# A change to a kernel

A Trainium2 kernel in Tile for eight cores. Each change is traced through the code before it is run; then its result is given, and at the end why.

## The inputs

From the reference program:

~~~python
kernel_name = 'mk_xattn_ffn_d1_seqx_r4_1ec210'
~~~

The reference program's inputs, by name, type and shape, before any split over the cores:

~~~text
x: bfloat16 [4, 512, 512]
ctx_512: bfloat16 [4, 1601, 128]
L0_xattn_Wq: bfloat16 [2048, 512]
L0_xattn_w_kc_q: bfloat16 [16, 128, 384]
L0_xattn_w_kc_kv: bfloat16 [16, 128, 128]
L0_xattn_W_qr: bfloat16 [16, 384, 64]
L0_xattn_W_kr: bfloat16 [16, 128, 64]
L0_xattn_Wo: bfloat16 [512, 2048]
L0_ffn_router_w: bfloat16 [512, 8]
L0_ffn_router_b: bfloat16 [8]
L0_ffn_expert_w: bfloat16 [8, 512, 512]
L0_ffn_expert_b: bfloat16 [8, 512]
L0_ffn_proj_w: bfloat16 [512, 512]
L0_ffn_proj_b: bfloat16 [512]
L0_ffn_norm_w: bfloat16 [512]
~~~

## The kernel

This version passes the check below.

~~~python
from contextlib import ExitStack
import ml_dtypes
import numpy as np
import concourse.bass as bass
from concourse import mybir
BF = mybir.dt.bfloat16
F32 = mybir.dt.float32
U32 = mybir.dt.uint32
ACT = mybir.ActivationFunctionType
ALU = mybir.AluOpType
PSUM = bass.MemoryType.PSUM
H, KD, DC, CQ, R = 16, 128, 128, 384, 64
D, L, E = 512, 1601, 8
NT = 13
LAST = L - 12 * 128
def input_shard_spec():
    return {}
def _tables():
    bf = ml_dtypes.bfloat16
    inv = (1.0 / 10000.0 ** (np.arange(0, CQ, 2, dtype=np.float32) / CQ)).astype(np.float32)
    f = np.arange(512, dtype=np.float32)[:, None] * inv[None, :]
    sin = np.repeat(np.sin(f), 2, axis=-1)
    cos = np.repeat(np.cos(f), 2, axis=-1)
    half = CQ // 2
    sgn = np.concatenate([sin[:, half:], -sin[:, :half]], axis=1)
    qt = np.stack([cos.T.reshape(128, 3, 512), sgn.T.reshape(128, 3, 512)], axis=2)
    inv = (1.0 / 10000.0 ** (np.arange(0, DC, 2, dtype=np.float32) / DC)).astype(np.float32)
    f = np.arange(NT * 128, dtype=np.float32)[:, None] * inv[None, :]
    sin = np.repeat(np.sin(f), 2, axis=-1)
    cos = np.repeat(np.cos(f), 2, axis=-1)
    ss = np.concatenate([-sin[:, : DC // 2], sin[:, DC // 2 :]], axis=1)
    head = np.stack([cos[:1536].reshape(128, 12, DC), ss[:1536].reshape(128, 12, DC)], axis=1)
    tail = np.stack([cos[1536:], ss[1536:]], axis=1)[:, :, None, :]
    kt = np.concatenate([head, tail], axis=2)
    sel = np.zeros((128, E, 128), np.float32)
    for e in range(E):
        sel[e, e, :] = 1.0
    return np.ascontiguousarray(qt).astype(bf), np.ascontiguousarray(kt).astype(bf), sel.astype(bf)
def kernel(tc, ins, outs):
    nc = tc.nc
    qt_np, kt_np, sel_np = _tables()
    qtab_d = nc.inline_tensor(qt_np, name="qtab")
    ktab_d = nc.inline_tensor(kt_np, name="ktab")
    sel_d = nc.inline_tensor(sel_np, name="bsel")
    idb_d = nc.inline_tensor(np.eye(128).astype(ml_dtypes.bfloat16), name="idb")
    idf_d = nc.inline_tensor(np.eye(128).astype(np.float32), name="idf")
    iota_d = nc.inline_tensor(np.tile(np.arange(E, dtype=np.float32), (128, 1)), name="iota")
    x_d = ins["x"][:, :, :].flatten_outer_dims()
    ctx_d = ins["ctx_512"]
    wq_d = ins["L0_xattn_Wq"]
    wkcq_d = ins["L0_xattn_w_kc_q"]
    wkckv_d = ins["L0_xattn_w_kc_kv"]
    wqr_v = ins["L0_xattn_W_qr"][:, :, :].rearrange("h (p c) r -> p h (c r)", c=3)
    wkr_d = ins["L0_xattn_W_kr"]
    wo_d = ins["L0_xattn_Wo"]
    ovw = outs[0][:, :, :].flatten_outer_dims().rearrange("(r t p) f -> t p r f", t=2, p=128)
    pid = nc.sync.partition_id()
    batch = pid // 2
    top = ExitStack()
    with top:
        const = top.enter_context(tc.tile_pool(name="const", bufs=1))
        work = top.enter_context(tc.tile_pool(name="work", bufs=2))
        pbuf = top.enter_context(tc.tile_pool(name="pbuf", bufs=2))
        ff = top.enter_context(tc.tile_pool(name="ff", bufs=1))
        at = top.enter_context(tc.tile_pool(name="at", bufs=2))
        psS = top.enter_context(tc.tile_pool(name="psS", bufs=2, space=PSUM))
        psO = top.enter_context(tc.tile_pool(name="psO", bufs=2, space=PSUM))
        phP = ExitStack()
        psP = phP.enter_context(tc.tile_pool(name="psP", bufs=2, space=PSUM))
        pp = phP.enter_context(tc.tile_pool(name="pp", bufs=1))
        pw = phP.enter_context(tc.tile_pool(name="pw", bufs=2))
        x_t = const.tile([128, 2, D], BF, name="x_t")
        nc.sync.dma_start(x_t[:], x_d[bass.ds(pid * 256, 256), :].rearrange("(t p) n -> p t n", p=128))
        idb = const.tile([128, 128], BF, name="idb_t")
        nc.sync.dma_start(idb[:], idb_d[:, :])
        wkr = pp.tile([128, H, R], BF, name="wkr")
        qtab = pp.tile([128, 3, 2, 256], BF, name="qtab_t")
        kv_raw = pp.tile([128, NT, DC], BF, name="kv_raw")
        ktab = pp.tile([128, 2, NT, DC], BF, name="ktab_t")
        wqT, wkcq, wqr, wqrR = {}, {}, {}, {}
        def load_q(g):
            wqT[g] = pp.tile([128, 4, 512], BF, name="wqT", bufs=3)
            nc.sync.dma_start_transpose(wqT[g][:], wq_d[g * 512 : (g + 1) * 512, :])
            wkcq[g] = pp.tile([128, 4, CQ], BF, name="wkcq", bufs=3)
            nc.sync.dma_start(wkcq[g][:], wkcq_d[g * 4 : g * 4 + 4, :, :].rearrange("h k q -> k h q"))
        def load_r(g):
            wqr[g] = pp.tile([128, 4, 3 * R], BF, name="wqr", bufs=3)
            nc.sync.dma_start(wqr[g][:], wqr_v[:, 4 * g : 4 * g + 4, :])
        def rot(g):
            wqrR[g] = pp.tile([128, 4, 3 * R], BF, name="wqrR", bufs=3)
            src = wqr_v[:, 4 * g : 4 * g + 4, :]
            nc.sync.dma_start(wqrR[g][0:64], src[64:128])
            nc.sync.dma_start(wqrR[g][64:128], src[0:64])
        load_q(0)
        nc.sync.dma_start(qtab[:], qtab_d[:, :, :, bass.ds((pid % 2) * 256, 256)])
        nc.sync.dma_start(
            kv_raw[:, 0:12, :], ctx_d[bass.ds(batch, 1), 0:1536, :].rearrange("b (p t) d -> p (b t) d", p=128)
        )
        nc.sync.dma_start(kv_raw[0:LAST, 12, :], ctx_d[bass.ds(batch, 1), 1536:L, :].rearrange("b l d -> (b l) d"))
        nc.sync.dma_start(ktab[:], ktab_d[:, :, :, :])
        nc.sync.dma_start(wkr[:], wkr_d[:, :, :].rearrange("h d r -> d h r"))
        load_r(0)
        rot(0)
        for g in range(1, 3):
            load_q(g)
            load_r(g)
            rot(g)
        wkvT = const.tile([128, H * KD], BF, name="wkvT")
        nc.sync.dma_start_transpose(wkvT[:], wkckv_d[:, :, :].flatten_outer_dims())
        load_q(3)
        load_r(3)
        rot(3)
        woT = const.tile([128, H, D], BF, name="woT")
        for g in range(4):
            nc.sync.dma_start_transpose(woT[:, 4 * g : 4 * g + 4, :], wo_d[:, g * 512 : g * 512 + 512])
        ew = ff.tile([128, E, 4, D], BF, name="ew")
        for e in range(E):
            nc.sync.dma_start(ew[:, e], ins["L0_ffn_expert_w"][e, :, :].rearrange("(c p) f -> p c f", p=128))
        pwt = ff.tile([128, 4, D], BF, name="pwt")
        nc.sync.dma_start(pwt[:], ins["L0_ffn_proj_w"][:, :].rearrange("(c p) f -> p c f", p=128))
        sel = ff.tile([128, E, 128], BF, name="sel")
        nc.sync.dma_start(sel[:], sel_d[:, :, :])
        eb = ff.tile([128, D], BF, name="eb")
        nc.gpsimd.memset(eb[:], 0.0)
        nc.sync.dma_start(eb[0:E], ins["L0_ffn_expert_b"][:, :])
        rwb = ff.tile([128, 4, E], BF, name="rwb")
        nc.sync.dma_start(rwb[:], ins["L0_ffn_router_w"][:, :].rearrange("(c p) e -> p c e", p=128))
        rbb = ff.tile([128, E], BF, name="rbb")
        nc.sync.dma_start(rbb[:], ins["L0_ffn_router_b"][:].unsqueeze(0).broadcast_to([128, E]))
        prb = ff.tile([128, D], BF, name="prb")
        nc.sync.dma_start(prb[:], ins["L0_ffn_proj_b"][:].unsqueeze(0).broadcast_to([128, D]))
        nwb = ff.tile([128, D], BF, name="nwb")
        nc.sync.dma_start(nwb[:], ins["L0_ffn_norm_w"][:].unsqueeze(0).broadcast_to([128, D]))
        idf = ff.tile([128, 128], F32, name="idf_t")
        nc.sync.dma_start(idf[:], idf_d[:, :])
        iota = ff.tile([128, E], F32, name="iota_t")
        nc.sync.dma_start(iota[:], iota_d[:, :])
        neghalf = const.tile([128, 2], F32, name="neghalf")
        nc.gpsimd.memset(neghalf[:], -0.5)
        econst = const.tile([128, 1], F32, name="econst")
        nc.gpsimd.memset(econst[:], float(np.e))
        warm = const.tile([128, 1], F32, name="warm")
        nc.scalar.activation(warm[:], neghalf[:, 0:1], ACT.Exp)
        def rstd_of(var_ap, eps, n, tag):
            ve = work.tile([128, n], F32, name=tag + "_ve")
            nc.vector.tensor_scalar(ve[:], var_ap, eps, None, ALU.add)
            rs = work.tile([128, n], F32, name=tag + "_rs")
            nc.gpsimd.tensor_tensor(rs[:], ve[:], neghalf[:, 0:n], ALU.pow)
            return rs
        xn = pp.tile([128, 2, D], BF, name="xn")
        mv = work.tile([128, 2, 2], F32, name="mv1")
        for t in range(2):
            st = work.tile([128, 6], F32, name="st1")
            nc.vector.bn_stats(st[:], x_t[:, t, :])
            nc.vector.bn_aggr(mv[:, t, :], st[:])
        xnT = pp.tile([128, 4, 256], BF, name="xnT")
        for t in range(2):
            rs1 = rstd_of(mv[:, t, 1:2], 1e-5, 1, f"ln1{t}")
            nc.vector.tensor_scalar(xn[:, t, :], x_t[:, t, :], mv[:, t, 0:1], rs1[:], ALU.subtract, ALU.mult)
            pxt = psO.tile([128, 4, 128], BF, name="pxt", tag="O")
            for cc in range(4):
                nc.tensor.transpose(pxt[:, cc, :], xn[:, t, cc * 128 : cc * 128 + 128], idb[:])
            dst = xnT[:, :, t * 128 : t * 128 + 128]
            if t == 0:
                nc.scalar.copy(dst, pxt[:])
            else:
                nc.vector.tensor_copy(dst, pxt[:])
        kv = const.tile([128, NT, 130], BF, name="kv")
        nc.gpsimd.memset(kv[:, :, 128:130], 1.0)
        kvT = const.tile([128, NT * 128], BF, name="kvT")
        wkrT = pp.tile([128, 8, 128], BF, name="wkrT")
        def kv_rope():
            ra = pp.tile([128, NT, DC], BF, name="ra")
            rb = pp.tile([128, NT, DC], BF, name="rb")
            for p, t0, t1 in ((128, 0, 8), (128, 8, 12), (LAST, 12, 13)):
                s = (slice(0, p), slice(t0, t1))
                eng = nc.vector if t1 < 12 else nc.gpsimd
                eng.tensor_tensor(ra[s], kv_raw[s], ktab[0:p, 0, t0:t1, :], ALU.mult)
                eng.tensor_tensor(
                    rb[0:p, t0:t1, 0:64], kv_raw[0:p, t0:t1, 64:128], ktab[0:p, 1, t0:t1, 0:64], ALU.mult
                )
                eng.tensor_tensor(
                    rb[0:p, t0:t1, 64:128], kv_raw[0:p, t0:t1, 0:64], ktab[0:p, 1, t0:t1, 64:128], ALU.mult
                )
                eng.tensor_tensor(kv[0:p, t0:t1, 0:128], ra[s], rb[s], ALU.add)
        def kv_tr():
            for t0, t1 in ((0, 8), (8, 13)):
                pk = psO.tile([128, 1024], BF, name="pk", tag="O")
                n = 0
                for t in range(t0, t1):
                    p = 128 if t < 12 else LAST
                    nc.tensor.transpose(pk[:, n : n + p], kv[0:p, t, 0:128], idb[0:p, 0:p])
                    n += p
                nc.scalar.copy(kvT[:, t0 * 128 : t0 * 128 + n], pk[:, 0:n])
        def wkr_prep():
            pk = psO.tile([128, 1024], BF, name="pk", tag="O")
            for j in range(8):
                nc.tensor.transpose(
                    pk[:, j * 128 : j * 128 + 128], wkr[:, 2 * j : 2 * j + 2, :].rearrange("p a b -> p (a b)"), idb[:]
                )
            nc.scalar.copy(wkrT[:].rearrange("p a b -> p (a b)"), pk[:])
        qa = [const.tile([128, 2, 4, 128], BF, name=f"qa{g}") for g in range(4)]
        qTs, rps, qbs = {}, {}, {}
        def pbank(n):
            return psP.tile([128, n, 256], F32, name="pq", tag="P")
        def stage1(g):
            qTs[g] = pw.tile([128, 4, 256], BF, name="qT")
            for i0 in range(0, 4, 2):
                pq = pbank(2)
                for i in range(2):
                    for cc in range(4):
                        nc.tensor.matmul(
                            pq[:, i, :],
                            wqT[g][:, cc, (i0 + i) * 128 : (i0 + i) * 128 + 128],
                            xnT[:, cc, :],
                            start=cc == 0,
                            stop=cc == 3,
                        )
                if g == 0 or i0 == 0:
                    nc.scalar.copy(qTs[g][:, i0 : i0 + 2], pq[:])
                else:
                    nc.vector.tensor_copy(qTs[g][:, i0 : i0 + 2], pq[:])
                yield
        def stage2(g):
            rps[g] = [pw.tile([128, 2, 4, 256], BF, name="rp", bufs=5) for _ in range(3)]
            for i0 in range(0, 4, 2):
                for c in range(3):
                    pb = pbank(2)
                    for i in range(2):
                        nc.tensor.matmul(
                            pb[:, i, :], wkcq[g][:, i0 + i, c::3], qTs[g][:, i0 + i, :], start=True, stop=True
                        )
                    qb = pw.tile([128, 2, 256], BF, name="qb", bufs=3)
                    if g == 1 and c == 1:
                        nc.vector.tensor_copy(qb[:], pb[:])
                    else:
                        nc.scalar.copy(qb[:], pb[:])
                    nc.vector.tensor_tensor(
                        rps[g][c][:, :, i0 : i0 + 2],
                        qb[:].unsqueeze(1).broadcast_to([128, 2, 2, 256]),
                        qtab[:, c].unsqueeze(2).broadcast_to([128, 2, 2, 256]),
                        ALU.mult,
                    )
                    yield
        def stage3(g):
            pr = pbank(2)
            for j in range(2):
                n = 0
                for c in range(3):
                    for w, wt in enumerate((wqr, wqrR)):
                        for s in range(2):
                            nc.tensor.matmul(
                                pr[64 * s : 64 * s + 64, j, :],
                                wt[g][:, 2 * j + s, c * R : c * R + R],
                                rps[g][c][:, w, 2 * j + s, :],
                                start=n == 0,
                                stop=n == 5,
                                tile_position=(0, 64 * s),
                            )
                        n += 1
            qr = pw.tile([128, 2, 256], BF, name="qr")
            nc.vector.tensor_copy(qr[:], pr[:])
            yield
            pa = [pbank(2) for _ in range(2)]
            for j in range(2):
                for s in range(2):
                    nc.tensor.matmul(
                        pa[s][:, j, :],
                        wkrT[64 * s : 64 * s + 64, 2 * g + j, :],
                        qr[64 * s : 64 * s + 64, j, :],
                        start=True,
                        stop=True,
                    )
            for s in range(2):
                dst = qa[g][:, :, s : s + 3 : 2, :].rearrange("p t h q -> p h t q")
                src = pa[s][:].rearrange("p h (t q) -> p h t q", t=2)
                if s == 0:
                    nc.scalar.copy(dst, src)
                else:
                    nc.vector.tensor_copy(dst, src)
            yield
        ao = [None, None]
        UNITS = [(0, 0), (1, 0), (0, 1), (1, 1), (0, 2), (0, 3), (1, 2), (1, 3)]
        lTs = {}
        def scores(u):
            t, g = UNITS[u]
            mov = qa[g][:, t].rearrange("p h q -> p (h q)")
            P = pbuf.tile([128, NT, 512], BF, name="P")
            for gi in range(7):
                S = psS.tile([128, 2, 512], F32, name="S", tag="S")
                if gi < 6:
                    for k in range(2):
                        lt = 2 * gi + k
                        nc.tensor.matmul(S[:, k, :], kvT[:, lt * 128 : lt * 128 + 128], mov, start=True, stop=True)
                    nc.scalar.activation(P[:, 2 * gi : 2 * gi + 2, :], S[:], ACT.Exp)
                else:
                    nc.tensor.matmul(S[0:LAST, 0, :], kvT[:, 1536:L], mov, start=True, stop=True)
                    nc.scalar.activation(P[0:LAST, 12, :], S[0:LAST, 0, :], ACT.Exp)
                yield P
        def pv(u, P):
            t, g = UNITS[u]
            ctxn = at.tile([128, 4, 128], BF, name="ctxn")
            n = 0
            for jj in range(2):
                O = psO.tile([128, 2, 129], F32, name="O", tag="O")
                for s in range(2):
                    i = 2 * jj + s
                    for lt in range(NT):
                        p = 128 if lt < 12 else LAST
                        nc.tensor.matmul(
                            O[:, s, :],
                            P[0:p, lt, i * 128 : i * 128 + 128],
                            kv[0:p, lt, 0:129],
                            start=lt == 0,
                            stop=lt == NT - 1,
                        )
                        n += 1
                        if n % 9 == 0:
                            yield
                rz = at.tile([128, 2], F32, name="rz")
                nc.vector.reciprocal(rz[:], O[:, :, 128])
                nc.vector.tensor_tensor(
                    ctxn[:, 2 * jj : 2 * jj + 2, :],
                    O[:, :, 0:128],
                    rz[:].unsqueeze(2).broadcast_to([128, 2, 128]),
                    ALU.mult,
                )
            yield
            pt = psO.tile([128, 512], BF, name="pt", tag="O")
            for i in range(4):
                nc.tensor.transpose(pt[:, i * 128 : i * 128 + 128], ctxn[:, i, :], idb[:])
            cT = at.tile([128, 4, 128], BF, name="cT")
            nc.vector.tensor_copy(cT[:].rearrange("p a b -> p (a b)"), pt[:])
            yield
            pl = psO.tile([128, 4, 128], F32, name="pl", tag="O")
            for i in range(4):
                h = 4 * g + i
                nc.tensor.matmul(pl[:, i, :], wkvT[:, h * 128 : h * 128 + 128], cT[:, i, :], start=True, stop=True)
            lT = at.tile([128, 4, 128], BF, name="lT", bufs=8)
            nc.vector.tensor_copy(lT[:], pl[:])
            lTs[u] = lT
            yield
        wo_done = [0, 0]
        def wo(u):
            t, g = UNITS[u]
            for i in range(4):
                h = 4 * g + i
                nc.tensor.matmul(ao[t][:], lTs[u][:, i, :], woT[:, h, :], start=wo_done[t] == 0, stop=wo_done[t] == 15)
                wo_done[t] += 1
            if wo_done[t] == 16:
                ffn_pre(t)
        st_ = {}
        def ffn_pre(t):
            x1 = aw.tile([128, D], F32, name="x1")
            nc.vector.tensor_tensor(x1[:], ao[t][:], x_t[:, t, :], ALU.add)
            st = work.tile([128, 6], F32, name="st2")
            nc.vector.bn_stats(st[:], x1[:])
            mv2 = work.tile([128, 2], F32, name="mv2")
            nc.vector.bn_aggr(mv2[:], st[:])
            rs = rstd_of(mv2[:, 1:2], 1e-5, 1, "ln2")
            xn2 = aw.tile([128, D], F32, name="xn2")
            nc.vector.tensor_scalar(xn2[:], x1[:], mv2[:, 0:1], rs[:], ALU.subtract, ALU.mult)
            ptf = psO.tile([128, 4, 128], F32, name="ptf", tag="O")
            for c in range(4):
                nc.tensor.transpose(ptf[:, c, :], xn2[:, c * 128 : c * 128 + 128], idf[:])
            x2T = aw.tile([128, 4, 128], BF, name="x2T")
            nc.vector.tensor_copy(x2T[:], ptf[:])
            x2Tf = aw.tile([128, 4, 128], F32, name="x2Tf")
            nc.scalar.copy(x2Tf[:], ptf[:])
            xn2b = aw.tile([128, D], F32, name="xn2b")
            nc.gpsimd.tensor_tensor(xn2b[:], xn2[:], prb[:], ALU.add)
            plg = psO.tile([128, E], F32, name="plg", tag="O")
            for c in range(4):
                nc.tensor.matmul(plg[:], x2Tf[:, c, :], rwf[:, c, :], start=c == 0, stop=c == 3)
            lg = work.tile([128, E], F32, name="lg")
            nc.vector.tensor_tensor(lg[:], plg[:], rbb[:], ALU.add)
            m8 = work.tile([128, 8], F32, name="m8")
            nc.vector.max(m8[:], lg[:])
            i8 = work.tile([128, 8], U32, name="i8")
            nc.vector.max_index(i8[:], m8[:], lg[:])
            dd = work.tile([128, 1], F32, name="dd")
            nc.vector.tensor_tensor(dd[:], m8[:, 1:2], m8[:, 0:1], ALU.subtract)
            ed = work.tile([128, 1], F32, name="ed")
            nc.gpsimd.tensor_tensor(ed[:], econst[:], dd[:], ALU.pow)
            i8f = work.tile([128, 2], F32, name="i8f")
            nc.vector.tensor_copy(i8f[:], i8[:, 0:2])
            w = work.tile([128, 2], F32, name="w12")
            ds = work.tile([128, 1], F32, name="ds")
            nc.vector.tensor_scalar(ds[:], ed[:], 1.0, None, ALU.add)
            nc.vector.reciprocal(w[:, 0:1], ds[:])
            nc.vector.tensor_tensor(w[:, 1:2], ed[:], w[:, 0:1], ALU.mult)
            fw = work.tile([128, E], F32, name="fw")
            fw2 = work.tile([128, E], F32, name="fw2")
            nc.vector.tensor_scalar(fw[:], iota[:], i8f[:, 0:1], w[:, 0:1], ALU.is_equal, ALU.mult)
            nc.vector.tensor_scalar(fw2[:], iota[:], i8f[:, 1:2], w[:, 1:2], ALU.is_equal, ALU.mult)
            nc.vector.tensor_tensor(fw[:], fw[:], fw2[:], ALU.add)
            st_[t] = (x1, xn2b, x2T, fw)
        def ffn_main(t):
            x1, xn2b, x2T, fw = st_[t]
            acc = None
            for e0 in range(0, E, 2):
                ph = psS.tile([128, 2, D], F32, name="ph", tag="S")
                for k in range(2):
                    e = e0 + k
                    for c in range(4):
                        nc.tensor.matmul(ph[:, k, :], x2T[:, c, :], ew[:, e, c, :], start=c == 0, stop=False)
                    nc.tensor.matmul(ph[:, k, :], sel[:, e, :], eb[:], start=False, stop=True)
                sl = aw.tile([128, 2, D], BF, name="sl")
                nc.scalar.activation(sl[:], ph[:], ACT.Silu)
                for k in range(2):
                    e = e0 + k
                    nacc = aw.tile([128, D], F32 if e < E - 1 else BF, name="accf" if e < E - 1 else "accb")
                    if acc is None:
                        nc.vector.tensor_scalar(nacc[:], sl[:, k], fw[:, e : e + 1], None, ALU.mult)
                    else:
                        nc.vector.scalar_tensor_tensor(
                            nacc[:], sl[:, k], fw[:, e : e + 1], acc[:], ALU.mult, ALU.add
                        )
                    acc = nacc
            ptc = psO.tile([128, 512], BF, name="ptc", tag="O")
            for c in range(4):
                nc.tensor.transpose(ptc[:, c * 128 : c * 128 + 128], acc[:, c * 128 : c * 128 + 128], idb[:])
            cbT = aw.tile([128, 4, 128], BF, name="cbT")
            nc.vector.tensor_copy(cbT[:].rearrange("p a b -> p (a b)"), ptc[:])
            po = psO.tile([128, D], F32, name="po", tag="O")
            for c in range(4):
                nc.tensor.matmul(po[:], cbT[:, c, :], pwt[:, c, :], start=c == 0, stop=c == 3)
            y = aw.tile([128, D], F32, name="y")
            nc.vector.tensor_tensor(y[:], po[:], xn2b[:], ALU.add)
            sq = aw.tile([128, D], BF, name="sq")
            ss = work.tile([128, 1], F32, name="ss")
            nc.scalar.activation(sq[:], y[:], ACT.Square, accum_out=ss[:])
            ms = work.tile([128, 1], F32, name="ms")
            nc.vector.tensor_scalar(ms[:], ss[:], 1.0 / D, 1e-6, ALU.mult, ALU.add)
            rr = work.tile([128, 1], F32, name="rr")
            nc.gpsimd.tensor_tensor(rr[:], ms[:], neghalf[:, 0:1], ALU.pow)
            yw = aw.tile([128, D], F32, name="yw")
            nc.gpsimd.tensor_tensor(yw[:], y[:], nwb[:], ALU.mult)
            mine = aw.tile([128, D], BF, name="mine")
            nc.vector.scalar_tensor_tensor(mine[:], yw[:], rr[:], x1[:], ALU.mult, ALU.add)
            every = aw.tile([128, 8, D], BF, name=f"every{t}", bufs=1)
            with tc.collective(replica_groups=[list(range(8))], shared_outs=[every[:]], sems=1) as cc:
                (recv,) = cc.sems
                inc = cc.remote_dma_broadcast_einops(every[:], mine[:], remote_sem=recv, repeat="R p f -> S p R f")
                cc.wait_inc(recv, inc, acquire=[every[:]])
            nc.sync.dma_start(ovw[t], every[:])
        def drain(*gens):
            for gen in gens:
                for _ in gen:
                    pass
        drain(stage1(0))
        kv_rope()
        drain(stage2(0))
        wkr_prep()
        kv_tr()
        drain(stage3(0))
        def qpieces():
            for g in range(1, 4):
                yield from stage1(g)
                yield from stage2(g)
                yield from stage3(g)
        def attention():
            tails = iter(())
            for u in range(8):
                for P in scores(u):
                    next(tails, None)
                    yield u
                drain(tails)
                tails = pv(u, P)
            drain(tails)
            yield 8
        qs = qpieces()
        pending = []
        wo_next = 0
        open_p = True
        for u in attention():
            if open_p:
                try:
                    next(qs)
                except StopIteration:
                    open_p = False
                    phP.close()
                    psA = top.enter_context(tc.tile_pool(name="psA", bufs=1, space=PSUM, reuse_waits="tile"))
                    ao = [psA.tile([128, 512], F32, name=f"ao{t}") for t in range(2)]
                    aw = top.enter_context(tc.tile_pool(name="aw", bufs=2, reuse_waits="tile"))
                    rwf = aw.tile([128, 4, E], F32, name="rwf", bufs=1)
                    nc.gpsimd.tensor_copy(rwf[:], rwb[:])
            elif wo_next in lTs:
                wo(wo_next)
                wo_next += 1
        while wo_next < 8:
            wo(wo_next)
            wo_next += 1
        ffn_main(0)
        ffn_main(1)
~~~

## The check

Each version is built for the chip and then run in the instruction-level simulator with its race detector on. The run must end, and the outputs must be finite and agree with the reference within bounds. A version can fail by a data race, a semaphore race, a deadlock, NaN or inf, wrong values, a read of memory that it has not written, or a refusal by the build. The simulator fills memory that was never written with NaN and refuses most reads of bytes that still belong to an earlier tile. Tile gives a tile its slot at its first write; tiles of one tag take their slots in the order in which the code first writes them, while other ready work may be reordered; a deadlock over slots is found when the kernel is built.

## Change 1, to the kernel above

~~~diff
--- before.py
+++ after.py
@@ -280,7 +280,7 @@
                     nc.vector.tensor_copy(dst, src)
             yield
         ao = [None, None]
-        UNITS = [(0, 0), (1, 0), (0, 1), (1, 1), (0, 2), (0, 3), (1, 2), (1, 3)]
+        UNITS = [(0, 0), (1, 0), (0, 1), (0, 2), (0, 3), (1, 1), (1, 2), (1, 3)]
         lTs = {}
         def scores(u):
             t, g = UNITS[u]
@@ -398,18 +398,27 @@
         def ffn_main(t):
             x1, xn2b, x2T, fw = st_[t]
             acc = None
-            for e0 in range(0, E, 2):
+            last = t == 1
+            ptc = psO.tile([128, 4, 128], F32, name="ptc", tag="O")
+            steps = [(0, 2), (2, 2), (4, 2), (6, 1), (7, 1)] if last else [(0, 2), (2, 2), (4, 2), (6, 2)]
+            if last:
+                dg = aw.tile([128, 128], BF, name="dg", bufs=1)
+                nc.vector.tensor_scalar(dg[:], idb[:], fw[:, 7:8], None, ALU.mult)
+            for e0, ne in steps:
                 ph = psS.tile([128, 2, D], F32, name="ph", tag="S")
-                for k in range(2):
+                for k in range(ne):
                     e = e0 + k
                     for c in range(4):
                         nc.tensor.matmul(ph[:, k, :], x2T[:, c, :], ew[:, e, c, :], start=c == 0, stop=False)
                     nc.tensor.matmul(ph[:, k, :], sel[:, e, :], eb[:], start=False, stop=True)
                 sl = aw.tile([128, 2, D], BF, name="sl")
-                nc.scalar.activation(sl[:], ph[:], ACT.Silu)
-                for k in range(2):
+                nc.scalar.activation(sl[:, 0:ne], ph[:, 0:ne], ACT.Silu)
+                for k in range(ne):
                     e = e0 + k
-                    nacc = aw.tile([128, D], F32 if e < E - 1 else BF, name="accf" if e < E - 1 else "accb")
+                    end = 6 if last else 7
+                    if e > end:
+                        break
+                    nacc = aw.tile([128, D], F32 if e < end else BF, name="accf" if e < end else "accb")
                     if acc is None:
                         nc.vector.tensor_scalar(nacc[:], sl[:, k], fw[:, e : e + 1], None, ALU.mult)
                     else:
@@ -417,11 +426,19 @@
                             nacc[:], sl[:, k], fw[:, e : e + 1], acc[:], ALU.mult, ALU.add
                         )
                     acc = nacc
-            ptc = psO.tile([128, 512], BF, name="ptc", tag="O")
             for c in range(4):
-                nc.tensor.transpose(ptc[:, c * 128 : c * 128 + 128], acc[:, c * 128 : c * 128 + 128], idb[:])
+                cs = slice(c * 128, c * 128 + 128)
+                if last:
+                    nc.tensor.matmul(ptc[:, c, :], acc[:, cs], idb[:], start=True, stop=False)
+                    nc.tensor.matmul(ptc[:, c, :], sl[:, 0, cs], dg[:], start=False, stop=True)
+                else:
+                    nc.tensor.matmul(ptc[:, c, :], acc[:, cs], idb[:], start=True, stop=True)
             cbT = aw.tile([128, 4, 128], BF, name="cbT")
-            nc.vector.tensor_copy(cbT[:].rearrange("p a b -> p (a b)"), ptc[:])
+            if last:
+                nc.scalar.copy(cbT[:, 0:2], ptc[:, 0:2])
+                nc.vector.tensor_copy(cbT[:, 2:4], ptc[:, 2:4])
+            else:
+                nc.vector.tensor_copy(cbT[:], ptc[:])
             po = psO.tile([128, D], F32, name="po", tag="O")
             for c in range(4):
                 nc.tensor.matmul(po[:], cbT[:, c, :], pwt[:, c, :], start=c == 0, stop=c == 3)
@@ -435,7 +452,7 @@
             rr = work.tile([128, 1], F32, name="rr")
             nc.gpsimd.tensor_tensor(rr[:], ms[:], neghalf[:, 0:1], ALU.pow)
             yw = aw.tile([128, D], F32, name="yw")
-            nc.gpsimd.tensor_tensor(yw[:], y[:], nwb[:], ALU.mult)
+            nc.vector.tensor_tensor(yw[:], y[:], nwb[:], ALU.mult)
             mine = aw.tile([128, D], BF, name="mine")
             nc.vector.scalar_tensor_tensor(mine[:], yw[:], rr[:], x1[:], ALU.mult, ALU.add)
             every = aw.tile([128, 8, D], BF, name=f"every{t}", bufs=1)
~~~

### Trace

1. The diff, hunk by hunk.
   - `UNITS`: positions 3 to 5 change from (1,1), (0,2), (0,3) to (0,2), (0,3), (1,1). This touches `scores`, `pv`, `wo`, the tiles `qa[g]`, `ao[t]` and `lTs`.
   - `ffn_main` head: `ptc` becomes F32 [128,4,128] under tag "O" and its `tile()` call moves up. `steps` splits the last pair for t = 1, and a new tile `dg` [128,128] BF appears in `aw`.
   - Expert loop: `ne` replaces 2, the `Silu` is narrowed to `0:ne`, and for t = 1 the running sum ends at e = 6.
   - `ptc`: transposes become matmuls against `idb`, plus a second matmul against `dg` for t = 1.
   - `cbT`: for t = 1 the evacuation is split between ScalarE and VectorE.
   - `yw`: GpSimd becomes VectorE.

2. `UNITS`, the consumer side. `scores(u)` takes `mov = qa[g][:, t].rearrange(...)` and reads it in each of seven trips (`for gi in range(7)`), each ending in `yield P`. `attention` yields once per trip, so there are 7 yields per unit. The main loop does `next(qs)` after every yield while `open_p` holds. So when trip gi of unit u is traced, exactly 7u + gi calls of `next(qs)` have completed. `drain(tails)` adds none.

3. The producer side. `qpieces` runs g = 1..3 through `stage1` (i0 = 0, 2: 2 yields), `stage2` (2 × 3 = 6 yields) and `stage3` (2 yields), which makes 10 per g. The only writes of `qa[g]` are the copies into `dst = qa[g][:, :, s : s + 3 : 2, :]`, between the two yields of `stage3`. They are therefore traced in call number 10 for g = 1, 20 for g = 2 and 30 for g = 3. `qa[0]` is written by `drain(stage3(0))` before attention starts.

4. Does each unit find its `qa` written? Units 0 and 1 use g = 0, which is ready. Unit 2 is (0,1): its first trip comes after 14 calls and 10 were needed. Unit 3 is now (0,2): its first trip comes after 21 calls and 20 were needed, so it holds by one call. Unit 4 is now (0,3): its first trip comes after 28 calls, and 30 were needed.

5. Following unit 4 by hand. At gi = 0, 28 calls are done; the 28th was the last yield of `stage2(3)`. The matmuls `nc.tensor.matmul(S[:, k, :], kvT[...], mov, ...)` for lt = 0 and 1 name `qa[3][:, 0]`, which no traced instruction has written. Call 29 runs the first part of `stage3(3)`, giving `pr` and `qr` only. At gi = 1 the matmuls for lt = 2 and 3 read `qa[3][:, 0]`, still unwritten. Call 30 then traces both copies into `qa[3]`. From gi = 2 on the read has a writer. Four matmuls are thus traced before their producer.

6. Could dependency tracking place the copies first? Dependencies follow the order in which the code issues accesses, so a read followed by a write gives a write-after-read edge: the copy of call 30 must come after those four matmuls. Reordering of ready work cannot reverse it. `qa3` is its own name in `const`, and a tile receives its slot at its first write, so at the time of these reads it has neither contents nor a slot. No memset of `qa` exists. The suspicion stands: this is a read of memory never written, and it occurs on every schedule.

7. How does the old order compare? There, unit 4 was (0,2), first traced after 28 calls with 20 needed, and unit 5 was (0,3), after 35 with 30 needed. The count agrees with the passing code and shows that the earlier place of (0,3) is what breaks.

8. The rest of the `UNITS` effect. `wo` runs u in order; for t = 0 the units are 0, 2, 3, 4, so `wo_done[0]` reaches 16 at u = 4, and for t = 1 it does so at u = 7. `start` is true once per `ao[t]`, and `elif wo_next in lTs` guards the reads in the main loop; the last loop runs after `drain(tails)`. This part closes.

9. `ptc`. Is the early `tile()` call a slot hazard in `psO` with two buffers? The slot comes at the first write, which is still after the expert loop, so nothing is held early. Its size is 4 × 128 × 4 = 2048 bytes, one bank. `start=True` for column block c clears bits of the whole bank, as the Trainium skill's PSUM page states, but block c − 1 has had both its matmuls by then and the data stays. Each pair of one c is adjacent, so the second adds. Closed.

10. The arithmetic of the matmuls. `acc[:, cs]` as the stationary operand with `idb` gives the transpose of `acc`. `sl[:, 0, cs]` with `dg` gives the transpose of Silu(e = 7) times `fw[:, 7]` per token, since `dg` is diagonal. For t = 1, `acc` after e = 6 is `accb` in BF, and `sl` is that of step (7, 1), whose half 0 was written by `nc.scalar.activation(sl[:, 0:ne], ...)`. For e = 7, `break` leaves `acc` alone. For t = 0, `end` = 7 and `accb` comes at e = 7. All operands are BF. Rounding to bf16 of `fw[:, 7]` is of the size already present.

11. `ph` with ne = 1: only `ph[:, 0, :]` is written and read. `dg` is written by VectorE from `idb` and `fw`, both written earlier, and costs 256 bytes per partition.

12. `cbT` split: ScalarE and VectorE read one bank of `ptc`. The bank tracking serialises two engines on one bank within a tensor, so no collision follows. `po` reads each block after the copy that writes it.

13. `yw` on VectorE takes two SBUF inputs, `y` and `nwb`, both starting at partition 0, so the quadrant hazard does not apply.

14. Weighing. The `ffn_main` edits close. The fault is in `UNITS`: unit (0,3) at position 4 reads `qa[3]` two trips before `stage3(3)` writes it, on every schedule. The forecast is a failure by a read of never-written memory, met as soon as the reads of `qa3` are handled. Whether the build or the simulator reports it is not settled by the printed lines; if the simulator let the bytes through, they would be NaN.

Verdict before the run: it reads memory that it has not written, or goes out of bounds (chance of passing: 4 in 100).

### Result

The version read memory that it had not written, or went out of bounds.

~~~text
concourse.bass_interp.WorkerFailure: Worker process crashed during simulation: 1 (exit code 1), 2 (exit code 1), 3 (exit code 1), 4 (exit code 1), 5 (exit code 1), 6 (exit code 1), 7 (exit code 1), 8 (exit code 1)
Worker 1 raised RuntimeError: Attempt to read data for sbuf tensor qa3_254 (id: 58) accessed memory that's uninitialized
(The other workers' errors are in this exception's `raised`, and on stderr.)
~~~

## Trying a fix

Steps 3 to 6 found it: `qa3_254` in the message is `qa[3]`, which unit 4, `(0, 3)`, reads after 28 calls of `next(qs)`, while `stage3(3)` writes it only in call 30. The repair must supply that writer before that read while keeping the new `UNITS`.

~~~diff
--- before.py
+++ after.py
@@ -261,5 +261,4 @@
             qr = pw.tile([128, 2, 256], BF, name="qr")
             nc.vector.tensor_copy(qr[:], pr[:])
-            yield
             pa = [pbank(2) for _ in range(2)]
             for j in range(2):
~~~

Without the first yield of `stage3` a group takes 9 calls, so `qa[1]`, `qa[2]` and `qa[3]` are written in calls 9, 18 and 27, before their first reads at 14, 21 and 28. Call 28 ends `qpieces` and closes `phP` after unit 3, earlier than before. The pools keep their sizes, and `wo` still waits for `lTs`. The remaining risk is a slot deadlock from the shifted interleaving, or a fault in `ffn_main` that the first one hid. Chance of passing: 88 in 100.

The patched version passed the check.

The run confirms that the patched version passes in the simulator; it was not run on a chip. The patch cures the fault: `qa[3]` is written in call 27, before the read after 28, and the new `UNITS` stays. It gives up one interleaving point per group, between the copy into `qr` and the `pa` matmuls. The margin is one call.

## Why change 1 failed

Tile derives order from the order in which the code issues accesses, so a later write never becomes the writer of an earlier read. The pace of `next(qs)` against the trips of `attention()` is therefore a correctness condition. Before the change, (0, 3) stood at position 5, after 35 trips, with `qpieces` already exhausted.

A chip would be harmed: the code feeds those scores from bytes that nothing wrote (not run).

The trace in hindsight. The forecast was right, and steps 3 to 5 decided it; their counts hold. Step 7 is false where it says unit 5 came "after 35 with 30 needed" calls: 35 trips had passed, but `qs` stops at call 31 and `open_p` turns false, so 31 calls were made. The margin was still enough. The same end bounds the count of step 2: "exactly 7u + gi" holds only up to 31 calls, which covers every trip that decided the case. The result settles step 14's open doubt, "Whether the build or the simulator reports it": the simulator did. The conclusions on `ffn_main` in steps 9 to 13 are supported by the patched version, which leaves `ffn_main` alone and passes.

To carry over. When consumer units are reordered against a generator that is advanced once per trip, recount for each unit how many producer calls have run before its first read, and compare that with the call that writes its tile.
